# Attention row-maximum pass: new order of the first two head-pair groups, later key placement, and a longer, shrinking lead over the exponent pass

A Trainium2 kernel in raw Bass, reviewed for correctness before it was run.

## The reference

~~~python
import numpy as np
import jax
import jax.numpy as jnp
def _softmax(x, axis=-1):
    return jax.nn.softmax(x, axis=axis)
def _gelu(x):
    return jax.nn.gelu(x, approximate=True)
def _silu(x):
    return jax.nn.silu(x)
def _sigmoid(x):
    return jax.nn.sigmoid(x)
def _layernorm(x, axis=-1, eps=1e-05):
    m = jnp.mean(x, axis=axis, keepdims=True)
    v = jnp.var(x, axis=axis, keepdims=True)
    return (x - m) / jnp.sqrt(v + eps)
def _scatter_add(tgt, idx, src, axis=0):
    return tgt.at[idx].add(src)
def _segment_sum(src, seg, n):
    return jax.ops.segment_sum(src, seg, n)
kernel_name = 'mk_macaron_d1_jaxref_r8_e3f896'
def setup_inputs(seed: int=0):
    np.random.seed(seed)
    _w = jnp.asarray
    def _L0_attn_setup():
        import jax, jax.numpy as jnp
        import numpy as np
        B, S, HID = (2, 256, 128)
        NH = 16
        HD = HID // NH
        BASE = 10000.0
        def rotate_half(x):
            x1, x2 = jnp.split(x, 2, axis=-1)
            return jnp.concatenate((-x2, x1), axis=-1)
        key = jax.random.key(seed)
        ks = jax.random.split(key, 9)
        sc = 1.0 / np.sqrt(HID)
        inp = {'x': jax.random.normal(ks[0], (B, S, HID), dtype=jnp.float32), 'wq': jax.random.normal(ks[1], (HID, HID), dtype=jnp.float32) * sc, 'bq': jnp.zeros((HID,), dtype=jnp.float32), 'wk': jax.random.normal(ks[2], (HID, HID), dtype=jnp.float32) * sc, 'bk': jnp.zeros((HID,), dtype=jnp.float32), 'wv': jax.random.normal(ks[3], (HID, HID), dtype=jnp.float32) * sc, 'bv': jnp.zeros((HID,), dtype=jnp.float32), 'wo': jax.random.normal(ks[4], (HID, HID), dtype=jnp.float32) * sc, 'bo': jnp.zeros((HID,), dtype=jnp.float32)}
        return inp
    _L0_attn_in = _L0_attn_setup()
    def _L0_ffn_setup():
        import jax, jax.numpy as jnp
        import numpy as np
        EPS = 1e-06
        LN_EPS = 1e-05
        def _absmean_core(W):
            gamma = jnp.mean(jnp.abs(W)) + EPS
            Ws = W / gamma
            Wq = jnp.sign(Ws) * jnp.minimum(jnp.round(jnp.abs(Ws)), 1.0)
            return (Wq, gamma)
        @jax.custom_vjp
        def absmean(W):
            return _absmean_core(W)[0]
        def _absmean_fwd(W):
            Wq, gamma = _absmean_core(W)
            return (Wq, gamma)
        def _absmean_bwd(gamma, g):
            return (g / gamma,)
        absmean.defvjp(_absmean_fwd, _absmean_bwd)
        def layernorm(x, w, b, eps=LN_EPS):
            mu = jnp.mean(x, axis=-1, keepdims=True)
            var = jnp.mean((x - mu) ** 2, axis=-1, keepdims=True)
            return (x - mu) * jax.lax.rsqrt(var + eps) * w + b
        key = jax.random.key(seed)
        k1, k2, k3 = jax.random.split(key, 3)
        d, h = (128, 512)
        B, T = (8, 256)
        return {'x': jax.random.normal(k1, (B, T, d), jnp.float32), 'W_fc': jax.random.normal(k2, (h, d), jnp.float32), 'ln_w': jnp.ones((h,), jnp.float32), 'ln_b': jnp.zeros((h,), jnp.float32), 'W_proj': jax.random.normal(k3, (d, h), jnp.float32)}
    _L0_ffn_in = _L0_ffn_setup()
    _d = {'L0_attn_x': _L0_attn_in['x'], 'L0_attn_wq': _L0_attn_in['wq'], 'L0_attn_bq': _L0_attn_in['bq'], 'L0_attn_wk': _L0_attn_in['wk'], 'L0_attn_bk': _L0_attn_in['bk'], 'L0_attn_wv': _L0_attn_in['wv'], 'L0_attn_bv': _L0_attn_in['bv'], 'L0_attn_wo': _L0_attn_in['wo'], 'L0_attn_bo': _L0_attn_in['bo'], 'L0_ffn_W_fc': _L0_ffn_in['W_fc'], 'L0_ffn_ln_w': _L0_ffn_in['ln_w'], 'L0_ffn_ln_b': _L0_ffn_in['ln_b'], 'L0_ffn_W_proj': _L0_ffn_in['W_proj']}
    _x0 = _d['L0_attn_x']
    _d['L0_attn_x'] = jax.random.normal(jax.random.fold_in(jax.random.key(seed), 1), (1, 2048, 128), dtype=_x0.dtype)
    del _x0
    return _d
def reference(L0_attn_x, L0_attn_wq, L0_attn_bq, L0_attn_wk, L0_attn_bk, L0_attn_wv, L0_attn_bv, L0_attn_wo, L0_attn_bo, L0_ffn_W_fc, L0_ffn_ln_w, L0_ffn_ln_b, L0_ffn_W_proj):
    def _L0_attn_ref(x, wq, bq, wk, bk, wv, bv, wo, bo):
        import jax, jax.numpy as jnp
        import numpy as np
        B, S, HID = (2, 256, 128)
        NH = 16
        HD = HID // NH
        BASE = 10000.0
        def rotate_half(x):
            x1, x2 = jnp.split(x, 2, axis=-1)
            return jnp.concatenate((-x2, x1), axis=-1)
        b, s, _ = x.shape
        def proj(w, bias):
            return (x @ w.T + bias).reshape(b, s, NH, HD).transpose(0, 2, 1, 3)
        q = proj(wq, bq)
        k = proj(wk, bk)
        v = proj(wv, bv)
        inv_freq = 1.0 / BASE ** (jnp.arange(0, HD, 2, dtype=jnp.float32) / HD)
        t = jnp.arange(s, dtype=jnp.float32)
        freqs = jnp.einsum('i,j->ij', t, inv_freq)
        emb = jnp.concatenate((freqs, freqs), axis=-1)
        cos = jnp.cos(emb)[None, None]
        sin = jnp.sin(emb)[None, None]
        q = q * cos + rotate_half(q) * sin
        k = k * cos + rotate_half(k) * sin
        scores = jnp.einsum('bhqd,bhkd->bhqk', q, k) / np.sqrt(HD).astype(np.float32)
        attn = jax.nn.softmax(scores, axis=-1)
        out = jnp.einsum('bhqk,bhkd->bhqd', attn, v)
        out = out.transpose(0, 2, 1, 3).reshape(b, s, HID)
        return out @ wo.T + bo
    def _L0_ffn_ref(x, W_fc, ln_w, ln_b, W_proj):
        import jax, jax.numpy as jnp
        import numpy as np
        EPS = 1e-06
        LN_EPS = 1e-05
        def _absmean_core(W):
            gamma = jnp.mean(jnp.abs(W)) + EPS
            Ws = W / gamma
            Wq = jnp.sign(Ws) * jnp.minimum(jnp.round(jnp.abs(Ws)), 1.0)
            return (Wq, gamma)
        @jax.custom_vjp
        def absmean(W):
            return _absmean_core(W)[0]
        def _absmean_fwd(W):
            Wq, gamma = _absmean_core(W)
            return (Wq, gamma)
        def _absmean_bwd(gamma, g):
            return (g / gamma,)
        absmean.defvjp(_absmean_fwd, _absmean_bwd)
        def layernorm(x, w, b, eps=LN_EPS):
            mu = jnp.mean(x, axis=-1, keepdims=True)
            var = jnp.mean((x - mu) ** 2, axis=-1, keepdims=True)
            return (x - mu) * jax.lax.rsqrt(var + eps) * w + b
        h = jnp.einsum('btd,hd->bth', x, absmean(W_fc))
        h = jax.nn.gelu(h, approximate=False)
        h = layernorm(h, ln_w, ln_b)
        return jnp.einsum('bth,dh->btd', h, absmean(W_proj))
    x = L0_attn_x
    x = x + 0.5 * _L0_ffn_ref(_layernorm(x, axis=-1), L0_ffn_W_fc, L0_ffn_ln_w, L0_ffn_ln_b, L0_ffn_W_proj)
    x = x + _L0_attn_ref(_layernorm(x, axis=-1), L0_attn_wq, L0_attn_bq, L0_attn_wk, L0_attn_bk, L0_attn_wv, L0_attn_bv, L0_attn_wo, L0_attn_bo)
    x = x + 0.5 * _L0_ffn_ref(_layernorm(x, axis=-1), L0_ffn_W_fc, L0_ffn_ln_w, L0_ffn_ln_b, L0_ffn_W_proj)
    return x
_drawn_inputs = setup_inputs
def setup_inputs(seed=0):
    import zlib
    import numpy as np
    out = dict(_drawn_inputs(seed))
    spreads = {'L0_attn_bq': (0.0, 0.8),
     'L0_attn_bk': (0.0, 0.8),
     'L0_attn_bv': (0.0, 0.8),
     'L0_attn_bo': (0.0, 0.8),
     'L0_ffn_ln_w': (1.0, 0.2),
     'L0_ffn_ln_b': (0.0, 0.1)}
    factors = {'L0_attn_wq': 8.0, 'L0_attn_wk': 8.0, 'L0_attn_wv': 3.562, 'L0_attn_wo': 3.195}
    for name, (base, spread) in spreads.items():
        noise = np.random.default_rng([zlib.crc32(name.encode()), seed]).standard_normal(out[name].shape)
        drawn = base * np.exp(spread * noise) if base else spread * noise
        out[name] = jnp.asarray(drawn.astype(out[name].dtype))
    for name, factor in factors.items():
        out[name] = (out[name] * factor).astype(out[name].dtype)
    return out
~~~

## The kernel before

This version passed the check below.

Parts that the change does not touch are left out, as marked.

~~~python
from contextlib import ExitStack
import numpy as np
import concourse.bass as bass
from concourse import mybir
F32 = mybir.dt.float32
BF16 = mybir.dt.bfloat16
ALU = mybir.AluOpType
ACT = mybir.ActivationFunctionType
AX = mybir.AxisListType
P = 128
S = 2048
D = 128
H = 512
NH = 16
HD = D // NH
NT = S // P
CT = 4
NC = NT // CT
CS = CT * P
KH = H // P
LN_EPS = 1e-5
ABS_EPS = 1e-6
Q_PART = (0, 1, 0, 1, 2, 0)
K_PART = (0, 1, 1, 0, 0, 2)
HR = 64
R_QK = len(Q_PART) * HD
R_ALL = R_QK + 3
PAIRS = NH // 2
SCALE = float(1.0 / np.sqrt(np.float32(HD)))
VW = 2 * HD
VCOLS = NH * VW + 32 - VW
A_STEP = CT * NC
B_STEP = 2 * NT
QH = CS // 2
PV_LAG = 2
LEAD = 25
PRING = 16
NG = NC * PAIRS
UNITS = NG * A_STEP
TOP_AT = 1
CUT_AT = 3
REC_AT = 6
OUT_AT = 2
ROW_DMAS = 4
OD_DMAS = 4
WIDE_FROM = (2 * (UNITS - LEAD) + 3) // 4 * 4
WIDE = 5
WIDE_OUT_AT = 6
LATE = {(NG - 2, 19): ("O", 0), (NG - 2, 23): ("O", 1), (NG - 2, 31): ("O", 2),
        (NG - 1, 11): ("F", 0), (NG - 1, 15): ("F", 1), (NG - 1, 23): ("F", 2), (NG - 1, 27): ("H", 0)}
WARM = 7
W_DMAS = 9
QK_SEQ = ("K0", "Q0", "K1", "K2", "K3")
UNIT_SEQ = ("K0", "Q0", "K1", "Q1", "K2", "Q2", "K3", "Q3")
PLACE_SEQ = (("K0", 0), ("Q0", 0), ("K1", 0), ("K0", 1), ("Q0", 1), ("K2", 0), ("K1", 1), ("K3", 0), ("K2", 1), ("K3", 1))
UNIT_BANKS = 3
PARTS = 3
VB = 3
PLACE = 4
Q_STEPS = 3
Q_DMAS = len(Q_PART)
C_EXP = 3
C_ONE = 1
C_RING = PRING // 2
def rope_tables():
    inv = (1.0 / 10000.0 ** (np.arange(0, HD, 2, dtype=np.float32) / np.float32(HD))).astype(np.float32)
    ang = (np.arange(S, dtype=np.float32)[:, None] * inv[None, :]).astype(np.float32).astype(np.float64)
    cos = np.concatenate([np.cos(ang), np.cos(ang)], 1)
    sin = np.concatenate([-np.sin(ang), np.sin(ang)], 1)
    both = np.stack([cos, sin], 0).astype(np.float32)
    both = np.broadcast_to(both.reshape(2, S, 1, HD), (2, S, NH, HD)).reshape(2, S, P)
    return np.ascontiguousarray(both.transpose(2, 0, 1))
def macaron(nc, x, wq, bq, wk, bk, wv, bv, wo, bo, w_fc, ln_w, ln_b, w_proj, out):
    rope_dram = nc.inline_tensor(rope_tables(), name="rope_tables").ap()
    q_dram = nc.dram_tensor("q_bounce", [NC - 1, P, 3, CS], BF16, kind="Internal").ap()
    recip_dram = nc.dram_tensor("recip_bounce", [NC - 1, P, CS // HD], F32, kind="Internal").ap()
    with ExitStack() as ctx:
        def sb(name, shape, dt=F32):
            return ctx.enter_context(nc.sbuf_tensor(name, shape, dt))
        def sem(name):
            return ctx.enter_context(nc.semaphore(name))
        ps = ctx.enter_context(nc.psum_tensor("ps", [P, 8, 512], F32))
        psb = ps[:, :, :].bitcast(BF16)
        FC, TP = 0, 7
        PR = (4, 6)
        TB, MB, WB = 4, 5, 6
        A0, EXP, PO = 0, (4, 5, 7), 6
        X = sb("X", [P, NT, D])
        X1 = sb("X1", [P, NT, D])
        X2 = sb("X2", [P, NT, D])
        Y = X1
        XB = sb("XB", [P, NT, D])
        ring = sb("ring", [P, PRING, CS])
        hid = ring[:, 0:KH, :]
        sq = ring[:, KH:2 * KH, :]
        sqsum = ring[:, 2 * KH:2 * KH + 2, :]
        XT = ring[:, 2 * KH + 2:2 * KH + 4, :]
        xn = sb("xn", [P, 2, CT, D])
        st = sb("st", [P, NT, 6])
        mv = sb("mv", [P, NT, 2])
        ve = sb("ve", [P, NT])
        rs = sb("rs", [P, NT])
        mean2 = sb("mean2", [P, CT])
        msq4 = sb("msq4", [P, CT])
        var4 = sb("var4", [P, CT])
        rsh = sb("rsh", [P, CT])
        eps = sb("eps", [P, CT])
        half_neg = sb("half_neg", [P, CT])
        ident = sb("ident", [P, P])
        identb = sb("identb", [P, P], BF16)
        ones = sb("ones", [P, P])
        early = sb("early", [P, 8 * CS])
# ... lines 113 to 130 left out
        WT = sb("WT", [P, 2, D])
        WQK = sb("WQK", [P, 2, 2, D])
# ... lines 133 to 146 left out
        KT = sb("KT", [P, PAIRS, S], BF16)
        QT = sb("QT", [P, PAIRS, S], BF16)
        XF = QT[:, 0:2, :].rearrange("p j n -> p (j n)").bitcast(F32)
        OT = X[:, :, :].rearrange("p t d -> p (t d)")
        OD = rope[:, :, 0:2 * CS].rearrange("p k (c n) -> p c k n", c=2)
        xl = rope[:, :, 2 * CS:4 * CS].rearrange("p a (b t d) -> p a b t d", b=2, t=CT)
        Vx = sb("Vx", [P, NT, VCOLS])
        mh = sb("mh", [P, 2, 2, CT, NC])
        top = sb("top", [P, 2 * CT])
        cuts = sb("cuts", [P, 2, 2 * CT])
# ... lines 157 to 217 left out
        placed = sem("placed")
        place_ev = sem("place_ev")
        q_step = sem("q_step")
        q_out = sem("q_out")
        q_in = [[sem(f"q_in{h}_{c}") for c in range(1, NC)] for h in range(2)]
        m_in = [[sem(f"m_in{h}_{j}") for j in range(PAIRS)] for h in range(2)]
        a_ready = sem("a_ready")
        a_free = sem("a_free")
        b_ready = sem("b_ready")
        p_ready = sem("p_ready")
# ... lines 228 to 247 left out
        def sum_rows(h, kind, half, g):
            j, c = g % PAIRS, g // PAIRS
            r, to = 64 * h + 32 * half + HD * kind, 64 * h + HD * j
            if kind and c < NC - 1:
                n = HD // 2
                return (dense[to + n * half:to + n * (half + 1), c % 2, :],
# ... lines 254 to 258 left out
        def unit_wait(eng, u):
# ... lines 260 to 262 left out
            else:
                eng.wait_ge(unit_kept, u + 1 - sum(owners))
        def late_tiles(bank):
            return ps[:, bank, :].rearrange("p (t d) -> p t d", t=CT)
        def o_tiles(c):
            return late_tiles(A0 + c % 2 if c < NC - 1 else TP)
# ... lines 269 to 278 left out
        def _(sp):
# ... lines 280 to 294 left out
            def sums(g):
                sp.wait_ge(po_free, g + C_ONE + 1)
                if g >= 2 * PAIRS and g % PAIRS == 0:
                    sp.wait_ge(ot_ready, g // PAIRS - 1)
                for kind in range(2):
# ... lines 300 to 316 left out
            rows(0)
            for g in range(NG):
                if g:
                    sums(g - 1)
                if g + 1 < NG:
                    rows(g + 1)
                if g > PAIRS and g % PAIRS == 3:
                    spread(g // PAIRS - 1)
                c = g // Q_STEPS
                if 1 <= c < NC:
                    if g % Q_STEPS == 0:
                        q_bounce(c)
                    else:
                        q_scatter(c, Q_DMAS // 2 * (g % Q_STEPS - 1))
            sums(NG - 1)
            for c in range(NC):
                sp.wait_ge(y_ready, c + 1)
# ... lines 334 to 337 left out
        def _(pool):
# ... lines 339 to 394 left out
            def q_piece(c, piece):
# ... lines 396 to 398 left out
                if piece == 0:
                    pool.wait_ge(unit_kept, 2 * c)
                    g.tensor_tensor(a, a, cosine, ALU.mult).then_inc(q_step, 1)
                    g.tensor_tensor(b, b, sine, ALU.mult).then_inc(q_step, 1)
                elif piece == 1:
                    pool.wait_ge(q_step, done + 2)
                    if c > 1:
# ... lines 406 to 419 left out
            MSTEPS = 4
# ... lines 421 to 446 left out
            def sums(i):
                pool.wait_ge(po_free, i + C_ONE + 1)
                if i >= 2 * PAIRS and i % PAIRS == 0:
                    pool.wait_ge(ot_ready, i // PAIRS - 1)
                for kind in range(2):
# ... lines 452 to 461 left out
            rows(0)
            for i in range(NG):
                if i == NG - 1:
                    for c in range(NC - 1):
                        ln_scale(2, c, c)
                if i:
                    sums(i - 1)
                if i + 1 < NG:
                    cut_max(i + 1)
                    rows(i + 1)
                if i > PAIRS and i % PAIRS == 4:
                    divide(i // PAIRS - 1)
                c = i // Q_STEPS
                if c + 1 < NC:
                    q_piece(c + 1, i % Q_STEPS)
                if 1 <= c < NC and i % Q_STEPS:
                    q_scatter(c, Q_DMAS // 2 * (i % Q_STEPS - 1))
                if i < NC:
                    bias_rows(i)
            for c in range(NC - 1):
                residual(1, c)
            sums(NG - 1)
            ln_scale(2, NC - 1, NC - 1)
            hidden_scale(1, 0)
# ... lines 486 to 490 left out
        def _(dve):
# ... lines 492 to 512 left out
            def abs_rows(n):
                dve.wait_ge((wf_in, wp_in)[n], 16)
                v.tensor_reduce(asum[:, n:n + 1], natural[n], AX.X, ALU.add, apply_absolute_value=True)\
                    .then_inc(abs_sum, 1)
            def ternary(n):
# ... lines 518 to 560 left out
            def add_squares(n):
                for k in range(1, KH):
                    dve.wait_ge(s_ready, n * KH + k + 1)
                    if k == 1 and n >= 2:
                        dve.wait_ge(pr_ready, n - 1)
                    if k > 1:
# ... lines 567 to 574 left out
            def variance(n):
# ... lines 576 to 583 left out
                dve.drain()
                v.tensor_scalar(var4[:, :], var4[:, :], 4.0 * LN_EPS, None, ALU.max).then_inc(h_var, 1)
            def update(n):
                o = results(n % 2)
# ... lines 588 to 600 left out
            def turned_half(x, k):
                s, n, c = QK_SEQ.index(x), "QK".index(x[0]), int(x[1])
                u = 2 * UNIT_SEQ.index(x) + k
                dve.wait_ge(unit_ready, u + 1)
                if s >= 2:
# ... lines 606 to 608 left out
            def turned_sum(x):
                s = QK_SEQ.index(x)
                dve.wait_ge(unit_turned, 2 * s + 2)
                v.tensor_tensor(turn[:, s % 2, 0, :], turn[:, s % 2, 0, :], turn[:, s % 2, 1, :], ALU.add)\
                    .then_inc(whole, 1)
            def rest(x):
                s = QK_SEQ.index(x)
                dve.wait_ge(cut0, s + 1)
                v.tensor_tensor(turn[:, s % 2, 1, :], turn[:, s % 2, 0, :], parts[s % PARTS][:, 0, :], ALU.subtract)\
                    .then_inc(rest_ready, 1)
            def last_part(x):
                s = QK_SEQ.index(x)
                dve.wait_ge(cut1, s + 1)
                v.tensor_tensor(parts[s % PARTS][:, 2, :], turn[:, s % 2, 1, :], parts[s % PARTS][:, 1, :], ALU.subtract)\
                    .then_inc(cut2, 1)
            def values(c):
                dve.wait_ge(v_ready, c + 1)
                v.tensor_tensor(Vx[:, c * CT:(c + 1) * CT, 0:NH * VW].rearrange("p t (h n) -> p t h n", n=VW)[:, :, :, 0:HD],
                                ps[:, VB, :].rearrange("p (t h n) -> p t h n", t=CT, n=HD),
                                biasB[:, 2, :].rearrange("p (h n) -> p h n", n=HD).unsqueeze(1)
                                .broadcast_to([P, CT, NH, HD]), ALU.add).then_inc(v_free, 1)
            add_squares(0)
            variance(0)
            update(0)
            stats1(0)
            add_squares(1)
            norm1(0)
            variance(1)
            add_squares(2)
            update(1)
            stats1(1)
            norm1(1)
            variance(2)
            add_squares(3)
            update(2)
            stats1(2)
            dve.wait_ge(rope_in, 32)
            dve.wait_ge(v_set, 1)
            variance(3)
            turned_half("K0", 0)
            norm1(2)
            values(0)
            turned_half("K0", 1)
            turned_sum("K0")
            update(3)
            turned_half("Q0", 0)
            rest("K0")
            turned_half("Q0", 1)
            values(1)
            stats1(3)
            turned_sum("Q0")
            last_part("K0")
            turned_half("K1", 0)
            rest("Q0")
            turned_half("K1", 1)
            norm1(3)
            turned_sum("K1")
            last_part("Q0")
            values(2)
            turned_half("K2", 0)
            rest("K1")
            turned_half("K2", 1)
            turned_sum("K2")
            last_part("K1")
            turned_half("K3", 0)
            values(3)
            turned_half("K3", 1)
            turned_sum("K3")
            def row_max(n):
                u = n % A_STEP
                q, kb = u % CT, u // CT
                bank = A0 + 2 * (n % 2)
                dve.wait_ge(a_ready, n + 1)
                v.tensor_reduce(mh[:, n // A_STEP % 2, :, q, kb], ps[:, bank:bank + 2, :], AX.X, ALU.max)\
                    .then_inc(a_free, 1)
            def whole_max(i):
                dve.wait_ge(a_free, (i + 1) * A_STEP)
                if i:
                    dve.wait_ge(mp_ready, i)
                v.tensor_reduce(top[:, :], mh[:, i % 2, :, :, :].rearrange("p h q n -> p (h q) n"), AX.X, ALU.max)\
                    .then_inc(top_ready, 1)
            def max_rows(i):
                dve.wait_ge(mp_ready, i + 1)
                if i >= 2:
                    for h in range(2):
                        dve.wait_ge(m_in[h][(i - 2) % PAIRS], 16 * ROW_DMAS * ((i - 2) // PAIRS + 1))
                v.transpose(mrow[:, i % 2, :], mp[:, i % 2, :]).then_inc(rows_ready, 1)
            def reciprocals(c):
                for h in range(2):
                    for x in range(2):
                        dve.wait_ge(o_out[h][x], 16 * OD_DMAS * (c + 1) * PAIRS // 2)
                sums = dense[:, c % 2, :] if c < NC - 1 else OD[:, c % 2, 1, :]
                v.reciprocal(sums, sums).then_inc(od_rec, 1)
            for n in range(UNITS):
                row_max(n)
                if n == 1:
                    rest("K2")
                if n == 2:
                    last_part("K2")
                if n == 4:
                    rest("K3")
                if n == 5:
                    last_part("K3")
                g, u = n // A_STEP, n % A_STEP
                if g and u == TOP_AT - 1:
                    whole_max(g - 1)
                if g and u == CUT_AT - 1:
                    max_rows(g - 1)
                if g > PAIRS and g % PAIRS == 3 and u == REC_AT:
                    reciprocals(g // PAIRS - 1)
            whole_max(NG - 1)
            max_rows(NG - 1)
            def take(c):
                dve.wait_ge(turned, c + 1)
                v.tensor_copy(XF[:, c * CS:(c + 1) * CS].rearrange("p (t d) -> p t d", t=CT), f_tiles(c)).then_inc(taken, 1)
            def output_chunk(c):
                dve.wait_ge(o_ready, c + 1)
                v.tensor_tensor(chunk(X2, c), o_tiles(c), chunk(X2, c), ALU.add).then_inc(x2_ready, 1)
                dve.wait_ge(x2_ready, c + 1)
                row_stats(X2, c, c)
            dve.wait_ge(x2_bias, NC)
            for c in range(NC - 1):
                output_chunk(c)
            dve.wait_ge(b_ready, (NG - 4) * B_STEP)
            for c in range(NC - 1):
                norm_rows(2, X2, c, c)
                if c:
                    take(c - 1)
            take(NC - 2)
            reciprocals(NC - 1)
            dve.wait_ge(od_rec, NC)
            v.tensor_tensor(OT[:, (NC - 1) * CS:NC * CS], OD[:, (NC - 1) % 2, 0, :], OD[:, (NC - 1) % 2, 1, :],
                            ALU.mult).then_inc(ot_ready, 1)
            add_squares(NC)
            output_chunk(NC - 1)
            variance(NC)
            norm_rows(2, X2, NC - 1, NC - 1)
            update(NC)
            add_squares(NC + 1)
            take(NC - 1)
            variance(NC + 1)
            update(NC + 1)
            add_squares(NC + 2)
            variance(NC + 2)
            add_squares(NC + 3)
            update(NC + 2)
            variance(NC + 3)
            update(NC + 3)
        @block.scalar
        def _(act):
            a = nc.scalar
            act.dma_start(lnw[:, :], ln_w.rearrange("(k p) -> p k", p=P), allow_slow_non_contiguous=True)\
                .then_inc(fold_w_in, 16)
            act.dma_start(lnb[:, :], ln_b.rearrange("(k p) -> p k", p=P), allow_slow_non_contiguous=True)\
                .then_inc(w_in, 16)
            for n, w in enumerate((wq, wk, wv, wo)):
                act.dma_start(w_n[:, n, :], w).then_inc(w_in, 16)
            for n, b in enumerate((bq, bk, bv, bo)):
                act.dma_start(biasB[:, n, :], b.partition_broadcast(P)).then_inc(w_in, 16)
            act.wait_ge(consts, 1)
            a.activation(table[:, 0:1], half_neg[:, 0:1], ACT.Gelu)
            act.wait_ge(consts, 2)
            chosen = stacked[:, :].rearrange("p (a h d) -> p a h d", a=2, h=2)
            for n in range(2):
                for r in range(len(Q_PART)):
# ... lines 774 to 795 left out
            def gelu(n, k):
                act.wait_ge(fc_ready, n * KH + k + 1)
                if n and k == 0:
                    act.wait_ge(hid_used, n)
                if n:
                    act.wait_ge(s_ready, (n - 1) * KH + k + 1)
                a.activation(hid[:, k, :], ps[:, FC + k, :], ACT.Gelu).then_inc(h_ready, 1)
            def square(n, k):
                act.wait_ge(h_ready, n * KH + k + 1)
                if n and k == 0:
                    act.wait_ge(sq_ready, n)
                a.activation(sq[:, k, :], hid[:, k, :], ACT.Square).then_inc(s_ready, 1)
# ... lines 808 to 835 left out
            for n in range(2, NC):
                gelus(n)
                squares(n)
            def first_cut(x):
                s = QK_SEQ.index(x)
                act.wait_ge(whole, s + 1)
                if s >= PARTS:
                    act.wait_ge(placed, 2 * PLACE_SEQ.index((QK_SEQ[s - PARTS], 1)) + 2)
                a.copy(parts[s % PARTS][:, 0, :], turn[:, s % 2, 0, :]).then_inc(cut0, 1)
            def second_cut(x):
                s = QK_SEQ.index(x)
                act.wait_ge(rest_ready, s + 1)
                a.copy(parts[s % PARTS][:, 1, :], turn[:, s % 2, 1, :]).then_inc(cut1, 1)
            def keep(c, k):
                u = 2 * UNIT_SEQ.index(f"Q{c}") + k
                act.wait_ge(unit_ready, u + 1)
                act.wait_ge(WpC_ready, 2)
                a.activation(qraw[:, c - 1, k, :], ps[:, u % UNIT_BANKS, :], ACT.Identity, bias=biasT[:, 0, k:k + 1])\
                    .then_inc(unit_kept, 1)
            def put(x, par, half):
                c, first = int(x[1]), 4 * half + par
                act.wait_ge(placed, 2 * PLACE_SEQ.index((x, par)) + half + 1)
                at = ps[:, PLACE + 2 * half:PLACE + 2 * half + 2, :]
                if x[0] == "K":
                    a.activation(KT[:, first:first + 3:2, c * CS:(c + 1) * CS], at, ACT.Identity, bias=k_ones[:, 3:4])\
                        .then_inc(place_ev, 1)
                else:
                    a.copy(QT[:, first:first + 3:2, c * CS:(c + 1) * CS], at).then_inc(place_ev, 1)
            take_xt(4)
            take_xt(5)
            first_cut("K0")
            second_cut("K0")
            keep(1, 0)
            take_xt(6)
            first_cut("Q0")
            put("K0", 0, 0)
            second_cut("Q0")
            keep(1, 1)
            put("K0", 0, 1)
            first_cut("K1")
            keep(2, 0)
            put("Q0", 0, 0)
            take_xt(7)
            second_cut("K1")
            keep(2, 1)
            put("Q0", 0, 1)
            keep(3, 0)
            keep(3, 1)
            put("K1", 0, 0)
            put("K1", 0, 1)
            put("K0", 1, 0)
            put("K0", 1, 1)
            first_cut("K2")
            put("Q0", 1, 0)
            put("Q0", 1, 1)
            first_cut("K3")
            second_cut("K2")
            put("K2", 0, 0)
            put("K2", 0, 1)
            put("K1", 1, 0)
            put("K1", 1, 1)
            second_cut("K3")
            put("K3", 0, 0)
            put("K3", 0, 1)
            put("K2", 1, 0)
            put("K2", 1, 1)
            put("K3", 1, 0)
            put("K3", 1, 1)
            def exp_tile(g, k):
                n = g * B_STEP + k
                act.wait_ge(b_ready, n + 1)
                if k % 2 == 0:
                    act.wait_ge(pv_done, n // 2 + 1)
                a.activation(ring[:, n % PRING, :], ps[:, exp_bank(n), :], ACT.Exp, scale=SCALE).then_inc(p_ready, 1)
            def take_out(g):
                act.wait_ge(pv_done, (g + 1) * NT + C_RING)
                if g >= 2:
                    for h in range(2):
                        act.wait_ge(o_out[h][g % 2], 16 * OD_DMAS * (g // 2))
                a.copy(outT[:, g % 2, :], ps[:, PO, 0:QH]).then_inc(po_free, 1)
            for g in range(NG):
                for k in range(B_STEP):
                    exp_tile(g, k)
                    if g and k == (OUT_AT if g * B_STEP < WIDE_FROM else WIDE_OUT_AT):
                        take_out(g - 1)
            take_out(NG - 1)
            for n in range(NC, 2 * NC):
                gelus(n)
                squares(n)
        @block.tensor
        def _(pe):
            t = nc.tensor
            def put_xt(n):
                pe.wait_ge(xn_ready, n + 1)
                bank = TP if n < NC else VB
                if n:
                    pe.wait_ge(xt_ready, n)
                if n == NC:
                    pe.wait_ge(h_ready, NC * KH)
                elif n > NC:
                    pe.wait_ge(v_free, n - NC)
                for i in range(CT):
                    last = t.transpose(ps[:, bank, i * P:(i + 1) * P], xn[:, n % 2, i, :], ident[:, :])
                last.then_inc(xt_done, 1)
            def expand_block(n, k):
                c = n % NC
                if n:
                    pe.wait_ge(h_ready, (n - 1) * KH + k + 1)
                t.matmul(ps[:, FC + k, :], WfcT[:, k * P:(k + 1) * P], XF[:, c * CS:(c + 1) * CS],
                         start=True, stop=True).then_inc(fc_ready, 1)
            def expand(n):
                for k in range(KH):
                    expand_block(n, k)
            def warm(n, bank):
                for _ in range(n):
                    t.matmul(ps[:, bank, 0:H], identb[:, :], warm_in[:, :], start=True, stop=True)
            def sum_abs(n):
                pe.wait_ge(abs_sum, n + 1)
                t.matmul(ps[:, MB, n:n + 1], ones[:, :], asum[:, n:n + 1], start=True, stop=True).then_inc(abs_all, 1)
            def turn_ternary(n):
# ... lines 956 to 975 left out
            def out_tile(i, parity):
                bank = PR[parity] + i // 2
                return ps[:, bank, i % 2 * (D + 2):(i % 2 + 1) * (D + 2)]
            def contract(n):
                pe.wait_ge(h_ready, (n + 1) * KH)
# ... lines 981 to 1000 left out
            def unit(x, k):
                u, n, c = 2 * UNIT_SEQ.index(x) + k, "QK".index(x[0]), int(x[1])
                pe.wait_ge(xt_ready, NC + c + 1)
                if u >= UNIT_BANKS:
# ... lines 1005 to 1010 left out
            def value_rows(c):
# ... lines 1012 to 1014 left out
                last.then_inc(v_ready, 1)
            def place_half(x, par, half):
                s, n, at = QK_SEQ.index(x), "QK".index(x[0]), PLACE_SEQ.index((x, par))
                pe.wait_ge(cut2, s + 1)
                if at:
                    pe.wait_ge(place_ev, 2 * at + half - 1)
                else:
                    pe.wait_ge(x1_ready, NC)
# ... lines 1023 to 1026 left out
                last.then_inc(placed, 1)
            pe.wait_ge(consts, 1)
            sum_abs(0)
            warm(WARM, FC)
            turn_ternary(0)
            sum_abs(1)
            put_xt(0)
            pe.wait_ge(wfc_ready, 1)
            pe.wait_ge(xt_ready, 1)
            expand_block(0, 0)
            expand_block(0, 1)
            turn_ternary(1)
            expand_block(0, 2)
            expand_block(0, 3)
            other_weights()
            put_xt(1)
            pe.wait_ge(xt_ready, 2)
            expand(1)
            put_xt(2)
            contract(0)
            put_xt(3)
            sum_squares(0)
            contract(1)
            expand(2)
            sum_squares(1)
            contract(2)
            expand(3)
            sum_squares(2)
            contract(3)
            put_xt(4)
            sum_squares(3)
            units("K0")
            value_rows(0)
            units("Q0")
            put_xt(5)
            pe.wait_ge(xt_ready, NC + 2)
            value_rows(1)
            units("K1")
            unit("Q1", 0)
            put_xt(6)
            place_half("K0", 0, 0)
            unit("Q1", 1)
            place_half("K0", 0, 1)
            units("K2")
            value_rows(2)
            unit("Q2", 0)
            place_half("Q0", 0, 0)
            put_xt(7)
            unit("Q2", 1)
            place_half("Q0", 0, 1)
            units("K3")
            value_rows(3)
            units("Q3")
            for half in range(2):
                place_half("K1", 0, half)
            def max_mm(m):
                n, x = m // 2, m % 2
                g, u = n // A_STEP, n % A_STEP
                j, c = g % PAIRS, g // PAIRS
                h, q, kb = 1 - x, u % CT, u // CT
                rows = slice(HR * h, HR * h + R_QK)
                if x == 0:
                    if n >= 2:
                        pe.wait_ge(a_free, n - 1)
                    elif n == 0:
                        for last in range(2 * len(UNIT_SEQ) - UNIT_BANKS, 2 * len(UNIT_SEQ)):
                            unit_wait(pe, last)
                        pe.wait_ge(v_free, NC)
                    if g == 0 and q == 0:
                        pe.wait_ge(place_ev, 2 * max(PLACE_SEQ.index((y, 0)) for y in ("Q0", f"K{kb}")) + 1)
                    if g == 1 and u == 0:
                        pe.wait_ge(place_ev, 2 * len(PLACE_SEQ))
                    if c and j == 0 and u == 0:
                        for part in range(2):
                            pe.wait_ge(q_in[part][c - 1], 16 * Q_DMAS)
                at = c * CS + q * P
                mm = t.matmul(ps[:, A0 + 2 * (n % 2) + h, :], QT[rows, j, at:at + P],
                              KT[rows, j, kb * CS:(kb + 1) * CS], start=True, stop=True)
                if x:
                    mm.then_inc(a_ready, 1)
            def exp_mm(g, k):
                kt, h = k // 2, k % 2
                n, j, c = g * B_STEP + k, g % PAIRS, g // PAIRS
                rows = slice(HR * h, HR * h + R_ALL)
                if k == 0:
                    for x in range(2):
                        pe.wait_ge(m_in[x][j], (c + 1) * 16 * ROW_DMAS)
                if n >= WIDE_FROM + WIDE:
                    pe.wait_ge(p_ready, n - WIDE + 1 + C_EXP)
                elif n >= WIDE_FROM + C_EXP:
                    pe.wait_ge(a_free, UNITS)
                elif n >= C_EXP:
                    pe.wait_ge(p_ready, n + 1)
                t.matmul(ps[:, exp_bank(n), :], KT[rows, j, kt * P:(kt + 1) * P], QT[rows, j, c * CS:(c + 1) * CS],
                         start=True, stop=True).then_inc(b_ready, 1)
            def pv_tile(n):
                g, kt = n // NT, n % NT
                if kt == 0:
                    pe.wait_ge(po_free, g + C_ONE)
                pe.wait_ge(p_ready, 2 * (n + 1) + C_EXP)
                for h in range(2):
                    col = (2 * (g % PAIRS) + h) * VW
                    for half in range(2):
                        r = 64 * h + 32 * half
                        mm = t.matmul(ps[r:r + 32, PO, 0:QH], Vx[:, kt, col:col + 32],
                                      ring[:, (2 * n + h) % PRING, half * QH:(half + 1) * QH],
                                      start=(kt == 0), stop=(kt == NT - 1))
                mm.then_inc(pv_done, 1)
            def late(kind, c):
                if kind == "O":
                    pe.wait_ge(ot_ready, c + 1)
                    if c < NC - 1:
                        pe.wait_ge(a_free, UNITS)
                        if c >= 2:
                            pe.wait_ge(x2_ready, c - 1)
                    for i in range(CT):
                        at = c * CS + i * P
                        last = t.matmul(o_tiles(c)[:, i, :], OT[:, at:at + P], WT[:, 1, :], start=True, stop=True)
                    last.then_inc(o_ready, 1)
                elif kind == "H":
                    pe.wait_ge(taken, 2)
                    expand_block(NC, 0)
                else:
                    pe.wait_ge(xn_ready, c + 2 * NC + 1)
                    if c == NC - 1:
                        pe.wait_ge(h_ready, (c - 1 + NC) * KH + 2)
                    for i in range(CT):
                        last = t.transpose(f_tiles(c)[:, i, :], xl[:, c // 2, c % 2, i, :], ident[:, :])
                    last.then_inc(turned, 1)
            for n in range(LEAD):
                max_mm(2 * n)
                max_mm(2 * n + 1)
                if n == 1:
                    place_half("K0", 1, 0)
                    place_half("K0", 1, 1)
                if n == 2:
                    place_half("Q0", 1, 0)
                if n == 3:
                    place_half("Q0", 1, 1)
                if n == 5:
                    place_half("K2", 0, 0)
                    place_half("K2", 0, 1)
                if n == 6:
                    place_half("K1", 1, 0)
                if n == 7:
                    place_half("K1", 1, 1)
                if n == 9:
                    place_half("K3", 0, 0)
                    place_half("K3", 0, 1)
                if n == 10:
                    place_half("K2", 1, 0)
                if n == 11:
                    place_half("K2", 1, 1)
                if n == 12:
                    place_half("K3", 1, 0)
                if n == 13:
                    place_half("K3", 1, 1)
                if n > A_STEP:
                    warm(1, EXP[1])
            for g in range(NG):
                for k in range(B_STEP):
                    n = g * B_STEP + k
                    exp_mm(g, k)
                    if k % 2 and n + 2 * LEAD < 2 * UNITS:
                        max_mm(n - 1 + 2 * LEAD)
                        max_mm(n + 2 * LEAD)
                    if n < WIDE_FROM:
                        if k % 2 and n // 2 >= PV_LAG:
                            pv_tile(n // 2 - PV_LAG)
                    elif k % 4 == 1 and n > WIDE_FROM + 1:
                        pv_tile(n // 2 - PV_LAG - 2)
                        pv_tile(n // 2 - PV_LAG - 1)
                    if (g, k) in LATE:
                        late(*LATE[g, k])
            pv_tile(NG * NT - 4)
            pv_tile(NG * NT - 3)
            pe.wait_ge(taken, NC - 1)
            expand_block(NC, 1)
            pv_tile(NG * NT - 2)
            pv_tile(NG * NT - 1)
            pe.wait_ge(p_ready, NG * B_STEP + C_EXP)
            expand_block(NC, 2)
            expand_block(NC, 3)
            pe.wait_ge(po_free, NG + C_ONE)
            expand(NC + 1)
            contract(NC)
            late("O", NC - 1)
            sum_squares(NC)
            expand(NC + 2)
            pe.wait_ge(x2_ready, NC)
            contract(NC + 1)
            late("F", NC - 1)
            sum_squares(NC + 1)
            contract(NC + 2)
            pe.wait_ge(taken, NC)
            expand(NC + 3)
            sum_squares(NC + 2)
            contract(NC + 3)
            sum_squares(NC + 3)
_INS = ['L0_attn_x', 'L0_attn_wq', 'L0_attn_bq', 'L0_attn_wk', 'L0_attn_bk', 'L0_attn_wv', 'L0_attn_bv',
        'L0_attn_wo', 'L0_attn_bo', 'L0_ffn_W_fc', 'L0_ffn_ln_w', 'L0_ffn_ln_b', 'L0_ffn_W_proj']
_OUTS = [((1, S, D), 'float32')]
def kernel(**inputs):
    import numpy as _np
    import concourse.bacc as _bacc
    from concourse import mybir as _mybir
    from concourse.bass_utils import run_bass_kernel_spmd as _run
    nc = _bacc.Bacc("TRN2", target_bir_lowering=False, num_devices=1)
    arrays, args = {}, []
    for name in _INS:
        a = _np.ascontiguousarray(inputs[name])
        arrays[f"in_{name}_dram"] = a
        args.append(nc.dram_tensor(f"in_{name}_dram", a.shape, _mybir.dt.from_np(a.dtype), kind="ExternalInput").ap())
    for i, (shape, dtype) in enumerate(_OUTS):
        dt = _mybir.dt.from_np(_np.dtype(dtype))
        args.append(nc.dram_tensor(f"out_{i}_dram", shape, dt, kind="ExternalOutput").ap())
    macaron(nc, *args)
    r = _run(nc, [arrays], core_ids=[0])
    return r.results[0]["out_0_dram"]
~~~

## The change

The score-maximum units of the first two head-pair groups are interleaved through an explicit `ORDER` table, so that TensorE can start on the key chunks already placed while later chunks are still being split and placed. The placement order and its steps on TensorE and ScalarE are moved to match. The maximum pass now starts 34 units ahead of the exponent pass. It gives up one unit of lead every 28 steps until it is back at 25, which keeps the tail schedule as it was.

~~~diff
--- before.py
+++ after.py
@@ -32,9 +32,11 @@
 A_STEP = CT * NC
 B_STEP = 2 * NT
 QH = CS // 2
 PV_LAG = 2
+LEAD_FIRST = 34
 LEAD = 25
+LEAD_STEP = 28
 PRING = 16
 NG = NC * PAIRS
 UNITS = NG * A_STEP
 TOP_AT = 1
@@ -42,8 +44,12 @@
 REC_AT = 6
 OUT_AT = 2
 ROW_DMAS = 4
 OD_DMAS = 4
+TURNS = ((0, 0), (1, 0), (0, 1), (1, 1), (0, 2), (0, 3), (1, 2), (1, 3))
+ORDER = [(g, q, kb) for g, kb in TURNS for q in range(CT)]
+ORDER += [(g, u % CT, u // CT) for g in range(2, NG) for u in range(A_STEP)]
+LAST_OF = [max(n for n, (of, _, _) in enumerate(ORDER) if of == g) for g in range(NG)]
 WIDE_FROM = (2 * (UNITS - LEAD) + 3) // 4 * 4
 WIDE = 5
 WIDE_OUT_AT = 6
 LATE = {(NG - 2, 19): ("O", 0), (NG - 2, 23): ("O", 1), (NG - 2, 31): ("O", 2),
@@ -51,9 +57,9 @@
 WARM = 7
 W_DMAS = 9
 QK_SEQ = ("K0", "Q0", "K1", "K2", "K3")
 UNIT_SEQ = ("K0", "Q0", "K1", "Q1", "K2", "Q2", "K3", "Q3")
-PLACE_SEQ = (("K0", 0), ("Q0", 0), ("K1", 0), ("K0", 1), ("Q0", 1), ("K2", 0), ("K1", 1), ("K3", 0), ("K2", 1), ("K3", 1))
+PLACE_SEQ = (("K0", 0), ("Q0", 0), ("K1", 0), ("K0", 1), ("Q0", 1), ("K1", 1), ("K2", 0), ("K3", 0), ("K2", 1), ("K3", 1))
 UNIT_BANKS = 3
 PARTS = 3
 VB = 3
 PLACE = 4
@@ -674,16 +680,15 @@
             values(3)
             turned_half("K3", 1)
             turned_sum("K3")
             def row_max(n):
-                u = n % A_STEP
-                q, kb = u % CT, u // CT
+                g, q, kb = ORDER[n]
                 bank = A0 + 2 * (n % 2)
                 dve.wait_ge(a_ready, n + 1)
-                v.tensor_reduce(mh[:, n // A_STEP % 2, :, q, kb], ps[:, bank:bank + 2, :], AX.X, ALU.max)\
+                v.tensor_reduce(mh[:, g % 2, :, q, kb], ps[:, bank:bank + 2, :], AX.X, ALU.max)\
                     .then_inc(a_free, 1)
             def whole_max(i):
-                dve.wait_ge(a_free, (i + 1) * A_STEP)
+                dve.wait_ge(a_free, LAST_OF[i] + 1)
                 if i:
                     dve.wait_ge(mp_ready, i)
                 v.tensor_reduce(top[:, :], mh[:, i % 2, :, :, :].rearrange("p h q n -> p (h q) n"), AX.X, ALU.max)\
                     .then_inc(top_ready, 1)
@@ -708,13 +713,13 @@
                 if n == 4:
                     rest("K3")
                 if n == 5:
                     last_part("K3")
+                if n - TOP_AT in LAST_OF:
+                    whole_max(LAST_OF.index(n - TOP_AT))
+                if n - CUT_AT in LAST_OF:
+                    max_rows(LAST_OF.index(n - CUT_AT))
                 g, u = n // A_STEP, n % A_STEP
-                if g and u == TOP_AT - 1:
-                    whole_max(g - 1)
-                if g and u == CUT_AT - 1:
-                    max_rows(g - 1)
                 if g > PAIRS and g % PAIRS == 3 and u == REC_AT:
                     reciprocals(g // PAIRS - 1)
             whole_max(NG - 1)
             max_rows(NG - 1)
@@ -889,13 +894,13 @@
             put("Q0", 1, 0)
             put("Q0", 1, 1)
             first_cut("K3")
             second_cut("K2")
-            put("K2", 0, 0)
-            put("K2", 0, 1)
             put("K1", 1, 0)
             put("K1", 1, 1)
             second_cut("K3")
+            put("K2", 0, 0)
+            put("K2", 0, 1)
             put("K3", 0, 0)
             put("K3", 0, 1)
             put("K2", 1, 0)
             put("K2", 1, 1)
@@ -1080,24 +1085,24 @@
             for half in range(2):
                 place_half("K1", 0, half)
             def max_mm(m):
                 n, x = m // 2, m % 2
-                g, u = n // A_STEP, n % A_STEP
+                g, q, kb = ORDER[n]
                 j, c = g % PAIRS, g // PAIRS
-                h, q, kb = 1 - x, u % CT, u // CT
+                h = 1 - x
                 rows = slice(HR * h, HR * h + R_QK)
                 if x == 0:
                     if n >= 2:
                         pe.wait_ge(a_free, n - 1)
                     elif n == 0:
                         for last in range(2 * len(UNIT_SEQ) - UNIT_BANKS, 2 * len(UNIT_SEQ)):
                             unit_wait(pe, last)
                         pe.wait_ge(v_free, NC)
-                    if g == 0 and q == 0:
-                        pe.wait_ge(place_ev, 2 * max(PLACE_SEQ.index((y, 0)) for y in ("Q0", f"K{kb}")) + 1)
-                    if g == 1 and u == 0:
+                    if g < 2 and q == 0:
+                        pe.wait_ge(place_ev, 2 * max(PLACE_SEQ.index((y, g)) for y in ("Q0", f"K{kb}")) + 1)
+                    if g == 2 and q == 0 and kb == 0:
                         pe.wait_ge(place_ev, 2 * len(PLACE_SEQ))
-                    if c and j == 0 and u == 0:
+                    if c and j == 0 and q == 0 and kb == 0:
                         for part in range(2):
                             pe.wait_ge(q_in[part][c - 1], 16 * Q_DMAS)
                 at = c * CS + q * P
                 mm = t.matmul(ps[:, A0 + 2 * (n % 2) + h, :], QT[rows, j, at:at + P],
@@ -1152,9 +1157,9 @@
                         pe.wait_ge(h_ready, (c - 1 + NC) * KH + 2)
                     for i in range(CT):
                         last = t.transpose(f_tiles(c)[:, i, :], xl[:, c // 2, c % 2, i, :], ident[:, :])
                     last.then_inc(turned, 1)
-            for n in range(LEAD):
+            for n in range(LEAD_FIRST):
                 max_mm(2 * n)
                 max_mm(2 * n + 1)
                 if n == 1:
                     place_half("K0", 1, 0)
@@ -1163,34 +1168,39 @@
                     place_half("Q0", 1, 0)
                 if n == 3:
                     place_half("Q0", 1, 1)
                 if n == 5:
+                    place_half("K1", 1, 0)
+                if n == 6:
+                    place_half("K1", 1, 1)
+                if n == 8:
                     place_half("K2", 0, 0)
+                if n == 9:
                     place_half("K2", 0, 1)
-                if n == 6:
-                    place_half("K1", 1, 0)
-                if n == 7:
-                    place_half("K1", 1, 1)
-                if n == 9:
+                if n == 11:
                     place_half("K3", 0, 0)
+                if n == 12:
                     place_half("K3", 0, 1)
-                if n == 10:
+                if n == 14:
                     place_half("K2", 1, 0)
-                if n == 11:
+                if n == 15:
                     place_half("K2", 1, 1)
-                if n == 12:
+                if n == 17:
                     place_half("K3", 1, 0)
-                if n == 13:
+                if n == 18:
                     place_half("K3", 1, 1)
-                if n > A_STEP:
+                if n > 19:
                     warm(1, EXP[1])
+            lead = LEAD_FIRST
             for g in range(NG):
                 for k in range(B_STEP):
                     n = g * B_STEP + k
                     exp_mm(g, k)
-                    if k % 2 and n + 2 * LEAD < 2 * UNITS:
-                        max_mm(n - 1 + 2 * LEAD)
-                        max_mm(n + 2 * LEAD)
+                    if k % 2 and lead > LEAD and n // 2 % LEAD_STEP == LEAD_STEP - 1:
+                        lead -= 1
+                    elif k % 2 and n + 2 * lead < 2 * UNITS:
+                        max_mm(n - 1 + 2 * lead)
+                        max_mm(n + 2 * lead)
                     if n < WIDE_FROM:
                         if k % 2 and n // 2 >= PV_LAG:
                             pv_tile(n // 2 - PV_LAG)
                     elif k % 4 == 1 and n > WIDE_FROM + 1:
~~~

## The check

The check is the build for the chip, then a run in the instruction-level simulator with its race detector on. The run must end, and the outputs must be finite and agree with the reference within bounds. The ways it can end:

A. it passes
B. a data race: two accesses to the same memory (SBUF, PSUM or DRAM) that nothing orders, a PSUM bank conflict among them
C. a semaphore race: a wait that different increments can meet, or an increment or clear that is not ordered with a wait and can change what the wait sees
D. deadlock or hang: instructions wait on each other for ever, whether the build finds the cycle, the simulator stops, or the run times out
E. NaN or inf turns up in an output or on the way
F. wrong values: finite, but they differ from the reference by more than the check allows
G. a read of memory that was never written or still holds another tile's data, or an access out of bounds
H. the build refuses the kernel: no space, an operand or instruction that the hardware rules do not allow, or a check of the builder such as low-precision accumulation
I. the chip stops the program with an error

## The review, before the run

**Order table.** Units 0-31 run as g0kb0, g1kb0, g0kb1, g1kb1, g0kb2, g0kb3, g1kb2, g1kb3. So `LAST_OF` is 23, 31, 47, 63 and so on. `whole_max` falls at n = 24, 32, 48 and `max_rows` at n = 26, 34, 50. From g = 2 these are the old positions. Group 31 is still handled after the loop.

**mh.** `row_max(32)` reuses slot 0, which `whole_max(0)` read at n = 24. `max_rows(0)` at n = 26 waits for `mp_ready` 1, which follows `top_ready` 1, so the reuse is ordered. Slot 1 at n = 48 is covered the same way by `max_rows(1)`. Safe.

**Unit count.** At n//2 = 26 unit 60 is issued, 27 is skipped, and 28 issues 28 + 33 = 61. Nine skips end at n//2 = 251 with lead 25. Unit 511 comes at n = 973, before `WIDE_FROM` = 976. Safe.

**Deadlock from the longer lead.** `max_rows(2)` blocks DVE after `row_max(50)`, with `a_free` = 51. It waits for Pool's `cut_max(2)`, which follows `sums(0)` and so `take_out(0)` and `pv_tile(15)`. PE issues unit 51 just before `pv_tile(15)` and needs `a_free` 50. This holds, narrowly. The next group has lead 33 at that point and more room. Unit 128 waits for `q_in` at n//2 = 97 (g = 6), after SP and Pool finish their g = 5 scatters. Safe.

**Placement order.** PE, ACT and `PLACE_SEQ` all give K0/0, Q0/0, K1/0, K0/1, Q0/1, K1/1, K2/0, K3/0, K2/1, K3/1. DVE's `last_part("K3")` at n = 5 waits on ACT's `second_cut("K3")`, which follows `put("K1", 1, 1)`. PE places that half at n = 6, needing only `a_free` 5. No cycle. `parts` reuse still waits for `placed` 8 and 10.

**KT and QT reads.** `place_ev` waits are 3, 9, 5, 11, 13, 15, 17 and 19 at n = 0, 4, 8, 12, 16, 20, 24 and 28, and 20 at n = 32. Pair 1 is in half 0 of parity 1, so `2 * index + 1` suffices for the operands. `exp_mm(0, 0)` comes after n = 32, so its reads and its banks are covered.

**PSUM banks 4-7.** This is the place that deserves the least trust. `place_half(..., 0)` fills banks 4 and 5, and ACT's `put` reads `ps[:, PLACE + 2 * half:PLACE + 2 * half + 2, :]`. `warm(1, EXP[1])` writes all 512 columns of bank 5 and has no wait of its own.

Formerly `warm` began at n = 17, just after the unit at n = 16 waited for `place_ev` 20, so every `put` was finished. That full wait has moved to n = 32, yet `warm` now starts under `if n > 19`.

PE's waits around n = 20 are these:
- `place_half("K3", 1, 0)` at n = 17 waits for `place_ev` 17.
- `place_half("K3", 1, 1)` at n = 18 waits for 18.
- The unit at n = 20 waits for 15 and for `a_free` 19.

ACT's `put("K3", 1, 0)` is increment 19, and PE first waits for 19 at n = 28. `a_free` 19 does not help: up to `row_max(18)` DVE's last dependence on ACT is `second_cut("K3")`, which ACT runs before that `put`.

So the `warm` matmuls at n = 20 to 27 write bank 5 while nothing orders them after ACT's read of it. The PSUM page of the Trainium skill says two engines on one bank and quadrant must be separated by a semaphore.

In likely timing the `put` takes about 1 µs and three DVE reductions take about 3.5 µs. The values may well come out right, but the ordering is absent, and a detector that follows semaphores should report it.

**Numerics.** The same maxima are taken over the same tiles in another order. Nothing changes.

A 0.12, B 0.80, C 0.01, D 0.03, E 0.01, F 0.02, G 0.01, H 0.00, I 0.00.

Forecast: B

## The result

The version failed with a data race.

~~~text
PsumBankConflict: PSUM bank conflict (core 0): PE WRITE(ps) and the earlier Activation READ(ps) both use PSUM bank 5, partitions 0-31, and nothing orders them: the earlier instruction is Activation instruction #114 and engine PE is only synchronized with Activation instructions through #113. Two engines may not access one 2048-byte PSUM bank within the same 32-partition quadrant at the same time, reads included and whether or not their bytes overlap (here partitions 0-127 on Activation and 0-127 on PE): the bank is one single-ported RAM per partition and the hardware does not arbitrate. On trn2 the NEFF runs to completion and NRT reports TRAINIUM_NC_ERROR_TYPE_PSUM_COLLISION (NRT_EXEC_COMPLETED_WITH_ERR, code 1004), a colliding read can return corrupted data and a colliding Activation or DVE write is mostly dropped; measured for every pairing of a PE write, an Activation read or write and a DVE read or write in one block, clean across quadrants and across banks. Order the two with a semaphore wait, or put them on different banks. (neuron-cc's scheduler fences such pairs, in a pass concourse does not run; Tile serializes the accesses to each PSUM bank.)
Prior Instruction I-3270 : ACT Activation wait:S[placed]>=19 out=[dt.bfloat16@KT_set+3584:[[16384, 128], [4096, 2], [1, 512]]] in=[dt.float32@ps_set+2048:[[4096, 128], [1, 1024]], dt.float32@k_ones_set+3:[[4, 128], [1, 1]], 1, 0] func=ActivationFunctionType.Identity  update:S[place_ev]++1
Current Instruction I-6555 :  PE Matmult out=[dt.float32@ps_set+2560:[[4096, 128], [1, 512]]] in=[dt.bfloat16@warm_in_set:[[512, 128], [1, 512]], dt.bfloat16@identb_set:[[128, 128], [1, 128]]] start_tensor_calc=True stop_tensor_calc=True tile_size=(128, 128) tile_position=(0, 0) 
~~~

## The repair

A later version passed the same check. Against the failing version:

~~~diff
--- before.py
+++ after.py
@@ -1182,19 +1182,19 @@
                     place_half("K3", 0, 1)
                 if n == 14:
                     place_half("K2", 1, 0)
                 if n == 15:
                     place_half("K2", 1, 1)
                 if n == 17:
                     place_half("K3", 1, 0)
                 if n == 18:
                     place_half("K3", 1, 1)
-                if n > 19:
+                if n > 27:
                     warm(1, EXP[1])
             lead = LEAD_FIRST
             for g in range(NG):
                 for k in range(B_STEP):
                     n = g * B_STEP + k
                     exp_mm(g, k)
                     if k % 2 and lead > LEAD and n // 2 % LEAD_STEP == LEAD_STEP - 1:
                         lead -= 1
                     elif k % 2 and n + 2 * lead < 2 * UNITS:
~~~

## Why

The tool names two instructions. The PE one reads `warm_in` and `identb` and writes `ps_set+2560`. 2560 is 5 × 512, so it is `warm(1, EXP[1])` with `EXP = (4, 5, 7)`.

The Activation one waits for `placed` 19 and writes `KT_set+3584`. 3584 is 2048 + 3 × 512, so pair 1, chunk 3. In `PLACE_SEQ`, ("K3", 1) has index 9, and half 0 waits for 2 × 9 + 0 + 1 = 19. It is `put("K3", 1, 0)`. It reads 1024 columns from `ps_set+2048`, banks 4 and 5, and its completion is `place_ev` increment 19.

**Before the change.** `warm` started at n = 17 (`if n > A_STEP:`). The unit at n = 16 had `if g == 1 and u == 0:` and waited for `2 * len(PLACE_SEQ)` = 20. Every `put` was therefore complete before the first `warm`, which needed no wait of its own.

**After the change.** The full wait sits under `if g == 2 and q == 0 and kb == 0:`, which `ORDER` puts at n = 32. `warm` starts at n = 20 (`if n > 19:`). The last three `place_ev` values PE has waited for by then, in code order, are:
- after n = 17, `place_half("K3", 1, 0)`: 2 × 9 + 0 − 1 = 17;
- after n = 18, `place_half("K3", 1, 1)`: 18;
- at n = 20, unit (0, 0, 3): 15.

The next wait for 19 is at n = 28, unit (1, 0, 3), where 2 × 9 + 1 = 19. The `a_free` waits do not help. DVE's last visible dependence on ScalarE in this stretch is `last_part("K3")` at n = 5, on `second_cut("K3")`, which ScalarE runs before this `put`. The `warm` matmuls at n = 20 to 27 thus have nothing after increment 18.

The message agrees. PE is synchronized through Activation #113 and the read is #114, its next instruction. ScalarE's code runs `put("K2", 1, 1)`, increment 18, directly before `put("K3", 1, 0)`.

**The repair.** The one changed line makes it `if n > 27:`. The first `warm` now follows the units at n = 28, and `max_mm(56)` has waited for `place_ev` 19. PE runs in order, so bank 5's last `put` is complete. Increment 20 is `put("K3", 1, 1)`, which reads banks 6 and 7 and does not concern bank 5. This is a real ordering, not a silenced check. It also drops 8 of the 14 `warm` matmuls, so n = 20 to 27 run without them. What that costs in clock rate is not shown.

The rest of the change stays in the passing version: `ORDER`, `LAST_OF`, the shrinking lead, the placement order and ScalarE's `put` order. None of it needed repair. An alternative that keeps the early start would be a `pe.wait_ge(place_ev, 19)` before the first `warm` (not run).

The printed text does not settle which of the trips n = 20 to 27 holds I-6555. Nor does it show whether the two accesses overlapped in time or were only unordered.

## On a chip

It could do harm: the PSUM page of the Trainium skill says a TensorE write and a ScalarE read on one bank and quadrant at once raise `PSUM_COLLISION` (status 1004) and can corrupt the read. By the code, a `warm` that landed before the `put` read bank 5 would also replace the last key chunk of pair 3. Whether the two would meet on a chip depends on timing, and no chip run is shown.

## The review in hindsight

The forecast was right, and the review named the pair the tool reports. The deciding step was to ask what orders a matmul that "has no wait of its own", and to list PE's `place_ev` waits up to n = 20: 17, 18 and 15 against the needed 19. It then closed the side route through `a_free`.

One flaw is the comfort drawn from timing: "the `put` takes about 1 µs and three DVE reductions take about 3.5 µs". That assumes ScalarE is not the late engine. If it is, PE stalls in `place_half("K3", 1, 1)` waiting for 18, after the unit at n = 18 has been issued. DVE can then finish `row_max(18)` during the stall, so `a_free` 19 is already met when PE goes on. Between the stall and `warm` there remain only the placement's matmuls and the four matmuls of units 19 and 20. The time from increment 18 to the first `warm` may then be about as short as the `put` itself. The forecast did not depend on this.

## What to carry to other kernels

When a wait is moved later or split into finer waits, list every instruction that stood behind the old wait and does not itself wait for the same event, filler matmuls included. For each, write down the highest semaphore value its engine has waited for by then, and compare it with the value that the last reader or writer of its PSUM bank on another engine posts. A dummy write to a bank needs the same ordering as a real one.
